# A change to a kernel

A Trainium2 kernel in raw Bass for eight cores. Each change is traced through the code before it is run; then its result is given, and at the end why.

## The inputs

From the reference program:

~~~python
kernel_name = 'mk_seq_preln_d1_jaxref_1024_8910de'
def setup_inputs(seed: int = 0):
    np.random.seed(seed)
    _w = jnp.asarray
    def _L0_attn_setup():
        import math
        import jax, jax.numpy as jnp
        import numpy as np
        N_HEADS = 16
        D_EMBED = 1024
        key = jax.random.key(seed)
        ks = jax.random.split(key, 5)
        b, l, d = (2, 2048, D_EMBED)
        return {'x': jax.random.normal(ks[0], (b, l, d), dtype=jnp.float32), 'w_in': jax.random.normal(ks[1], (3 * d, d), dtype=jnp.float32) * 0.02, 'b_in': jax.random.normal(ks[2], (3 * d,), dtype=jnp.float32) * 0.02, 'w_out': jax.random.normal(ks[3], (d, d), dtype=jnp.float32) * 0.02, 'b_out': jax.random.normal(ks[4], (d,), dtype=jnp.float32) * 0.02}
    _L0_attn_in = _L0_attn_setup()
    def _L0_ffn_setup():
        import jax, jax.numpy as jnp
        import numpy as np
        DIM = 1024
        def _reference_tuple_inner(x, W_r, W_k, W_v, mu_r, mu_k):
            B, T, C = x.shape
            x_prev = jnp.concatenate([jnp.zeros((B, 1, C), x.dtype), x[:, :-1, :]], axis=1)
            xr = mu_r * x + (1.0 - mu_r) * x_prev
            xk = mu_k * x + (1.0 - mu_k) * x_prev
            r = jax.nn.sigmoid(jnp.einsum('btc,dc->btd', xr, W_r))
            k = jnp.einsum('btc,dc->btd', xk, W_k)
            k_act = jnp.square(jax.nn.relu(k))
            out = r * jnp.einsum('btc,dc->btd', k_act, W_v)
            new_state = x[:, -1, :]
            return (out, new_state)
        key = jax.random.key(seed)
        ks = jax.random.split(key, 6)
        B, T, C = (8, 2048, DIM)
        x = jax.random.normal(ks[0], (B, T, C), dtype=jnp.float32)
        s = 1.0 / np.sqrt(C)
        W_r = jax.random.uniform(ks[1], (C, C), jnp.float32, -s, s)
        W_k = jax.random.uniform(ks[2], (C, C), jnp.float32, -s, s)
        W_v = jax.random.uniform(ks[3], (C, C), jnp.float32, -s, s)
        mu_r = jax.random.uniform(ks[4], (C,), jnp.float32)
        mu_k = jax.random.uniform(ks[5], (C,), jnp.float32)
        return {'x': x, 'W_r': W_r, 'W_k': W_k, 'W_v': W_v, 'mu_r': mu_r, 'mu_k': mu_k}
    _L0_ffn_in = _L0_ffn_setup()
    _d = {
        "L0_attn_x": _L0_attn_in["x"],
        "L0_attn_w_in": _L0_attn_in["w_in"],
        "L0_attn_b_in": _L0_attn_in["b_in"],
        "L0_attn_w_out": _L0_attn_in["w_out"],
        "L0_attn_b_out": _L0_attn_in["b_out"],
        "L0_ffn_W_r": _L0_ffn_in["W_r"],
        "L0_ffn_W_k": _L0_ffn_in["W_k"],
        "L0_ffn_W_v": _L0_ffn_in["W_v"],
        "L0_ffn_mu_r": _L0_ffn_in["mu_r"],
        "L0_ffn_mu_k": _L0_ffn_in["mu_k"],
    }
    _x0 = _d["L0_attn_x"]
    _d["L0_attn_x"] = jax.random.normal(jax.random.fold_in(jax.random.key(seed), 1), (16, 2048, 1024), dtype=_x0.dtype)
    del _x0
    return _d
~~~

## The kernel

This version passes the check below. Parts that the changes do not touch are left out, as marked.

~~~python
import numpy as np
import ml_dtypes
import concourse.bass as bass
import concourse.mybir as mybir
from concourse.bass_utils import run_bass_kernel_spmd
from contextlib import ExitStack
F32 = mybir.dt.float32
BF16 = mybir.dt.bfloat16
AF = mybir.ActivationFunctionType
OP = mybir.AluOpType
NH, DH, C, T = 16, 64, 1024, 2048
NCH = 8
NSEQ = 2
NWIN = 8
BIG = 3.0e38
EPS = 1e-5
RT_HALF = 0.7071067811865476
WIDX = {m: 2 * i for i, m in enumerate(("K", "Q", "V", "O", "F", "R", "G"))}
CAST_ORDER = (4, 5, 6, 7, 0, 8, 9, 10, 12, 11, 13, 2, 3, 1)
N_DIRECT = 4
HX, HR = 2, 3
HEAD = 12
def k_slot(s, c):
    return c if s == 0 else (8 + c if c < 4 else c - 4)
def pair_no(w, d, lt):
    return 32 * w + (4 * d + lt if w < 7 else 8 * lt + d)
def pair_of(p):
    w, i = p // 32, p % 32
    return (w, i // 4, i % 4) if w < 7 else (w, i % 8, i // 8)
def window_groups(w):
    at = {i: [] for i in range(64)}
    between = {i: [] for i in range(64)}
    def put(i, *item):
        at[i].append(item)
    def mid(i, *item):
        between[i].append(item)
    if w == 0:
# ... lines 38 to 52 left out
            if t + 6 < 16:
                put(3 * t + 6, "xl", 22 + t)
    if w > 0:
        post_groups(put, mid, w - 1, {4: 6, 7: 0}.get(w, 2))
        if w < 7 and w != 4:
            for d in range(8):
                put(56 + d, "grp", "Q", w + 1, d, 0)
# ... lines 60 to 87 left out
        elif w in (5, 6):
            put(8, "hT", (w - 1) % 2, 1, w - 3, w)
    if w < 7:
        for lt in range(4):
            put((60 if w == 4 else 58) + lt, "xload", w, lt)
    else:
        last_block(put)
    return at, between
def last_block(put):
    for half in range(2):
        for lt in range(4):
            put(18 + 4 * half + lt, "grp", "V", 7, half, lt)
    for lt in range(3):
        put((20, 36, 52)[lt], "alpha", 7, lt)
        put((36, 38, 53)[lt], "vmul", 7, lt)
    for lt in range(4):
        put((50, 51, 53, 54)[lt], "xload", 7, lt)
    for lt in range(3):
        for half in range(2):
            put(54 + 2 * lt + half, "grp", "O", 7, half, lt)
        for half in range(2):
            put(57 + 2 * lt, "stat", "ln2", 7, lt, half)
        put(57 + 2 * lt, "ln2", 7, lt)
        if lt < 2:
            put(59 + 2 * lt, "norm", "ln2", 7, lt)
    put(62, "mixk", 7, 0)
def last_stages(add):
    add(("norm", "ln2", 7, 2))
    add(("alpha", 7, 3))
    add(("vmul", 7, 3))
    add(("mixr", 7, 0))
    add(("mixk", 7, 2))
    add(("mixk", 7, 1))
    for half in range(2):
        add(("grp", "O", 7, half, 3))
    add(("grp", "R", 7, 0, 0))
    for half in range(2):
        add(("stat", "ln2", 7, 3, half))
    add(("ln2", 7, 3))
    add(("norm", "ln2", 7, 3))
    add(("mixr", 7, 1))
    add(("mixr", 7, 2))
    add(("mixk", 7, 3))
    add(("mixr", 7, 3))
    add(("grp", "R", 7, 1, 0))
    for part in range(2):
        for c in range(8):
            add(("grp", "F", 7, c, part))
    for lt in range(1, 4):
        for half in range(2):
            add(("grp", "R", 7, half, lt))
    for half in range(2):
        for lt in range(4):
            add(("grp", "G", 7, half, lt))
def post_groups(put, mid, w, late):
    put(1, "recip", w)
    mid(2, "alpha", w)
    for half in range(2):
        for lt in range(4):
            put(4 * half + lt, "grp", "V", w, half, lt)
    for lt in range(4):
        for half in range(2):
            put(10 + 2 * lt + half, "grp", "O", w, half, lt)
            put(12 + 2 * lt + half, "stat", "ln2", w, lt, half)
        mid(14 + 2 * lt, "ln2", w, lt)
        put(15 + 2 * lt, "norm", "ln2", w, lt)
    turn = {0: 20, 1: 20, 3: 24}.get(w, 18)
    for lt in range(4):
        put(max(turn, (18, 20, 20, 21)[lt]), "mixk", w, lt)
    for lt in range(4):
        put(27 + late + 2 * lt, "mixr", w, lt)
    for c in range(8):
        put(30 + late + c, "grp", "F", w, c, 0)
    for half in range(2):
        for lt in range(4):
            r_at = 38 + lt if half == 0 else (46, 47, 49, 51)[lt]
            g_at = 42 + lt if half == 0 else (48, 50, 52, 53)[lt]
            put(r_at + late, "grp", "R", w, half, lt)
            put(g_at + late, "grp", "G", w, half, lt)
            put(g_at + late + (1 if w == 6 and half == 1 else 3), "store", w, half, lt)
def build_order():
    order = [("xl", n) for n in range(HEAD)]
    pend = []
    def add(item):
        if item[0] == "grp":
            while pend:
                order.append(("ev",) + pend.pop(0))
            order.append(item)
            pend.append(item[1:])
        else:
            order.append(item)
    for n in range(18):
        if n < 16:
            for half in range(2):
                order.append(("stat", "ln1", n, half))
            order.append(("ln1", n))
        if 1 <= n < 17:
            order.append(("norm", "ln1", n - 1))
            if n - 1 + HEAD < 16:
                order.append(("xl", n - 1 + HEAD))
        if n >= 2:
            order.append(("turn", n - 2))
            for at, g in ((5, ("K", 0, 0, 0)), (7, ("Q", 0, 0, 0)), (9, ("K", 0, 0, 1)),
                          (12, ("K", 0, 0, 2)), (15, ("K", 0, 0, 3))):
                if n - 2 == at:
                    add(("grp",) + g)
    for w in range(NWIN):
        at, between = window_groups(w)
        for i in range(64):
            p, mh = 32 * w + i // 2, i % 2
            order.append(("score", p, mh))
            while pend:
                order.append(("ev",) + pend.pop(0))
            for item in between[i]:
                order.append(item)
            order.append(("rowb", p, mh))
            if mh == 0 and p > 0:
                order.append(("exp", 2 * p - 1))
            if mh == 1:
                order.append(("exp", 2 * p))
            if w > 0 and not any(item[0] == "grp" for item in at[i]):
                order.append(("fill", p))
            for item in at[i]:
                add(item)
    while pend:
        order.append(("ev",) + pend.pop(0))
    order.append(("exp", 511))
    last_stages(add)
    while pend:
        order.append(("ev",) + pend.pop(0))
    return order
IN_ROWS = {("R", 1): 3, ("F", 0): 4, ("F", 1): 5, ("G", 0): 6}
def row_place(r):
    if r < 64:
        return r % 3
    return (3, 1, 2, 0)[r % 4] if r < 496 else (1, 2, 0)[(r - 496) % 3]
def row_of(loc):
    i = (3, row_place(509), row_place(510), row_place(511))[loc - 3]
    return i, max(r for r in range(512) if row_place(r) == i)
def group_weight(kind, a, b, c):
    if kind in ("K", "Q"):
        return WIDX[kind] + b // 4
    if kind == "F":
        return WIDX[kind] + b // 4
    return WIDX[kind] + b
def group_block(kind, a, b, c):
    if kind == "K":
        return (a, c)
    return (a // 4, a % 4)
def plan():
    order = build_order()
    gno, wslot, loads = {}, {}, []
# ... lines 240 to 243 left out
    hwait, hready = {}, {}
    mixwait = {}
    for item in order:
        if item[0] == "grp":
# ... lines 248 to 277 left out
            hcount[buf] += 1
            hbuf[(s, b)] = [buf, hcount[buf]]
            hwait[item] = (pe_done[buf], hcount[buf])
        elif item[0] == "mixk":
            mixwait[item] = (pe_done[HX], pe_done[HR])
            for key in [k for k, v in hbuf.items() if v[0] in (HX, HR)]:
                del hbuf[key]
# ... lines 285 to 291 left out
    for item in order:
# ... lines 293 to 296 left out
            out.append(("wload", 1))
        if item == ("score", 2, 0):
            out.append(("wload", 2))
        if item == ("score", 251, 0):
            out.append(("wload", at_row[3]))
        if item == ("vmul", 7, 3):
            out.append(("wload", at_row[4]))
            out.append(("wload", at_row[5]))
        if item == ("norm", "ln2", 7, 3):
            out.append(("wload", at_row[6]))
            out.append(("wload", len(loads) - 1))
        if item[0] == "grp":
            g += 1
            for n in by_group.get(g, []):
                if n < len(loads) - 1:
                    out.append(("wload", n))
    return out, gno, wslot, loads, hwait, hready, mixwait
def build_program():
    nc = bass.Bass("TRN2", target_bir_lowering=False)
    x_in = nc.dram_tensor("x_in", [NSEQ, T, C], F32, kind="ExternalInput")
    wpk = nc.dram_tensor("wpk", [14, 128, 4096], F32, kind="ExternalInput")
    cols_in = nc.dram_tensor("cols_in", [128, 48], F32, kind="ExternalInput")
    ident_in = nc.dram_tensor("ident_in", [128, 128], BF16, kind="ExternalInput")
    out_tm = nc.dram_tensor("out_tm", [NSEQ, T, C], F32, kind="ExternalOutput")
    hscr = nc.dram_tensor("hscr", [NSEQ, T, C], BF16, kind="Internal")
    wscr = nc.dram_tensor("wscr", [14, 128, 4096], BF16, kind="Internal")
    bscr = nc.dram_tensor("bscr", [3, 2048], BF16, kind="Internal")
    ctx = ExitStack()
    A = ctx.enter_context
    def sb(name, cols, dt):
        return A(nc.sbuf_tensor(name, [128, cols], dt))
# ... lines 328 to 332 left out
    xkT, xrT = hts[HX], hts[HR]
    optT = sb("optT", 4096, BF16)
# ... lines 335 to 337 left out
    xr_ = xs[2:]
# ... lines 339 to 341 left out
    opb = sb("opb", 4 * 512, BF16)
    ident = sb("ident", 128, BF16)
# ... lines 344 to 352 left out
    alpha = sb("alpha", 128, F32)
# ... lines 354 to 358 left out
    sg = [A(nc.psum_tensor("sg%d" % i, [128, 1024], F32)) for i in range(3)]
    pacc = [A(nc.psum_tensor("pacc%d" % i, [128, 512], F32)) for i in range(2)]
    order, gno, wslot, loads, hwait, hready, mixwait = plan()
    def sem(name):
        return A(nc.semaphore(name))
# ... lines 364 to 371 left out
    s_d7 = sem("last_diff_made")
    s_m7 = sem("last_scaled_made")
    s_xk7 = sem("last_xk_made")
    s_xr7 = sem("last_xr_made")
    s_vp7 = sem("last_opt_made")
# ... lines 377 to 383 left out
    s_tr = [sem("h_turned%d" % i) for i in range(4)]
    s_hT = [sem("hT_loaded%d" % i) for i in range(4)]
    s_opt = [sem("opt_turned%d" % i) for i in range(4)]
    s_out = [sem("out_stored%d" % i) for i in range(4)]
    s_grp = sem("grp_done")
    BF = [sem("bank_free0"), sem("bank_free1")]
# ... lines 390 to 396 left out
    s_al = sem("alpha_step")
# ... lines 398 to 401 left out
    s_prev = sem("prev_made")
    s_d = sem("diff_made")
    s_m = sem("scaled_made")
    s_xk = sem("xk_made")
    s_xr = sem("xr_made")
    s_ka = sem("ka_made")
    s_fin = sem("sum_made")
    s_ini = sem("init_made")
    block = A(nc.Block())
    def ev(g):
        return BF[g % 2], g // 2 + 1
    norm_no, tr_cnt, st_cnt = {}, {}, {}
    ntr, nst = [0] * 4, [0] * 8
    hb_free, tr_of, st_of = {}, {}, {}
    for item in order:
        if item[0] in ("ln1", "ln2"):
# ... lines 418 to 427 left out
    for item in order:
# ... lines 429 to 439 left out
    def ln1_x(n):
        i, cnt = x_cnt[("xl", n)]
        return (head_x[i], s_head[i], 16 * cnt) if n < 16 else (xs[i][:, :], s_x[i], 16 * cnt)
    def row_buf(i):
        return x_ln[:, :] if i == 3 else srow[:, i * 2048:(i + 1) * 2048]
    def w_place(loc):
        return wbuf[:, loc * 4096:(loc + 1) * 4096] if loc < 3 else row_buf(row_of(loc)[0]).bitcast(BF16)
    def w_cols(label, m):
        o = (label[2] % 4) * 1024 + m * 128
        return w_place(wslot[label][0])[:, o:o + 128]
    def w_rows(label, m):
        return w_place(wslot[label][0])[:, m * 512:(m + 1) * 512]
    def s_full(r):
        return row_buf(row_place(r))
    def s_rows(r, mh):
        return s_full(r)[:, mh * 1024:(mh + 1) * 1024]
# ... lines 456 to 459 left out
    def turned(n):
        return sg[n % 3][:, 0:512].bitcast(BF16)
    def hb_tile(n):
        if 8 <= n < 32:
            return kb[:, 16384 + (n % 8) * 1024:16384 + (n % 8 + 1) * 1024]
        return hb[:, (n % 4) * 1024:(n % 4 + 1) * 1024]
    def tb(i):
        return tmp[:, i * 512:(i + 1) * 512]
    def tr(w, k):
        return tb(k % 4) if w < 6 else tb((k + 2) % 4)
    def h2(hf, lt, shift):
        o = 16 + lt * 128 + shift
        return h2T.rearrange("p (m c) -> p m c", m=8)[:, 4 * hf:4 * hf + 4, o:o + 128]
    def tile3(t, hf, lt):
        return t.rearrange("p (m c) -> p m c", m=8)[:, 4 * hf:4 * hf + 4, lt * 128:(lt + 1) * 128]
    def v7(k):
        return kb[:, 4 * 2048 + k * 1024:4 * 2048 + (k + 1) * 1024].bitcast(F32)
    def last_t(hf):
        return v7(3 + 4 * hf).rearrange("p (m c) -> p m c", m=4)
    def opt_of(w):
        return optT if w < 7 else hts[0]
    def f_cols(w, part):
        return (0, 512) if w < 7 else ((0, 384) if part == 0 else (384, 512))
    def tmix(w, hf):
        t = opb[:, hf * 1024:(hf + 1) * 1024].bitcast(F32) if w < 6 else tb(2 + hf)
        return t.rearrange("p (m c) -> p m c", m=4)
    def ob(w, k):
        return tb(k % 4) if w < 6 else tb(k % 2)
    def mu3(o, hf):
        return cols[:, o + 4 * hf:o + 4 * hf + 4].unsqueeze(2).to_broadcast([128, 4, 128])
    def fvt(i):
        return fv[:, i * 512:(i + 1) * 512]
    @block.tensor
    def _(e):
        done = 0
        for item in order:
            kind = item[0]
            if kind == "fill":
                w, d, lt = pair_of(item[1])
                e.wait_ge(*ev(done - 2))
                for m in range(6):
                    e.matmul(pacc[done % 2][:, :], ident[:, :], kb[:, k_slot(w // 4, d) * 2048:k_slot(w // 4, d) * 2048 + 512],
                             start=True, stop=True)
            elif kind == "score":
                _, p, mh = item
                w, d, lt = pair_of(p)
                if lt == 0:
                    need = [gno[("K", w // 4, d, 2 * mh)], gno[("K", w // 4, d, 2 * mh + 1)], gno[("Q", w, d, 0)]]
                    for g in need:
                        e.wait_ge(*ev(g))
                n = 2 * p + mh
                if n > 0:
# ... lines 512 to 535 left out
            elif kind == "grp":
# ... lines 537 to 555 left out
                elif what == "O":
                    e.wait_ge(s_opt[c], 32 * (a + 1))
                elif what == "F" and a < 7:
                    e.wait_ge(s_xk, 8 * (a + 1))
                elif what == "F":
                    e.wait_ge(s_xk, 60)
                    e.wait_ge(s_xk7, 2 * (c + 1))
                elif what == "R" and (a < 7 or c < 2):
                    e.wait_ge(s_xr, 8 * a + 2 * c + 2)
                elif what == "R":
                    e.wait_ge(s_xr7, 2 * (c - 1))
                elif what == "G":
                    e.wait_ge(s_ka, 8 * (a + 1) if a < 7 else 72)
                if g >= 2:
                    e.wait_ge(*ev(g - 2))
                f0, f1 = f_cols(a, c) if what == "F" else (0, 512)
                po = pacc[g % 2][:, 0:f1 - f0]
# ... lines 573 to 578 left out
                for m in range(8):
# ... lines 580 to 586 left out
                    mm = e.matmul(po, lhs, rhs, start=(m == 0 and what not in ("V", "O")), stop=(m == 7))
                mm.then_inc(s_grp, 1)
    @block.vector
    def _(e):
        for item in order:
            kind = item[0]
            if kind in ("score", "rowb"):
                _, p, mh = item
                n = 2 * p + mh
                for ab in ((0,) if kind == "score" else (1,)):
# ... lines 597 to 607 left out
                    else:
                        e.wait_ge(s_row, 4 * p + ab + 1)
                        e.tensor_scalar(s_rows(r, 1), src, 1.0, nm[:, (r % 4) * 2:(r % 4) * 2 + 1],
                                        op0=OP.mult, op1=OP.min, accum_out=col).then_inc(s_row, 1)
            elif kind == "stat":
                tile, half = item[1:-1], item[-1]
# ... lines 614 to 619 left out
                else:
# ... lines 621 to 623 left out
                    else:
                        e.wait_ge(*ev(gno[("O", w, half, lt)]))
                    src = xr_[lt]
                if n >= 4 and half == 0:
# ... lines 628 to 637 left out
                e.wait_ge(s_turn, n + 1)
                e.tensor_copy(hts[n // 4].rearrange("p (m c) -> p m c", m=8)[:, :, (n % 4) * 128:(n % 4 + 1) * 128],
                              turned(n).rearrange("p (m c) -> p m c", m=8)).then_inc(s_tv, 1)
            elif kind == "mixk" and item[1] == 7 and item[2] >= 2:
                _, w, lt = item
                e.wait_ge(s_prev, w + 1)
                e.wait_ge(s_grp, max(mixwait[item]) + 1)
                for t in range(lt - 1, lt + 1):
                    e.wait_ge(s_tr[t], 16 * tr_of[norm_no[("ln2", w, t)]])
                k = 2 * (lt - 2)
                for hf in range(2):
                    e.tensor_tensor(tile3(xrT, hf, lt), h2(hf, lt, 0), h2(hf, lt, -1), op=OP.subtract).then_inc(s_d7, 1)
                for hf in range(2):
                    e.wait_ge(s_d7, k + hf + 1)
                    if lt == 2:
                        e.wait_ge(s_vp7, 2)
                    else:
                        e.wait_ge(s_xr7, hf + 1)
                    e.tensor_tensor(last_t(hf), tile3(xrT, hf, lt), mu3(16, hf), op=OP.mult).then_inc(s_m7, 1)
                for hf in range(2):
                    e.wait_ge(s_m7, 2 * k + hf + 1)
                    e.tensor_tensor(tile3(xkT, hf, lt), last_t(hf), h2(hf, lt, -1), op=OP.add).then_inc(s_xk7, 1)
            elif kind == "mixr" and item[1] == 7 and item[2] >= 2:
                _, w, lt = item
                k = 2 * (lt - 2)
                for hf in range(2):
                    e.wait_ge(s_xk7, k + hf + 1)
                    e.tensor_tensor(last_t(hf), tile3(xrT, hf, lt), mu3(24, hf), op=OP.mult).then_inc(s_m7, 1)
                for hf in range(2):
                    e.wait_ge(s_m7, 2 * k + 2 + hf + 1)
                    e.tensor_tensor(tile3(xrT, hf, lt), last_t(hf), h2(hf, lt, -1), op=OP.add).then_inc(s_xr7, 1)
            elif kind == "vmul" and item[2] == 3:
                e.wait_ge(s_al, 22)
                for half in range(2):
                    e.wait_ge(*ev(gno[("V", 7, half, 3)]))
                    if half == 0:
                        for j in range(4):
                            e.wait_ge(s_opt[j], 32 * 8 if j < 3 else 32 * 7)
                    al = alpha[:, 64 + 48 + 8 * half:64 + 48 + 8 * half + 8]
                    t3 = v7(4 * half + 3).rearrange("p (h d) -> p h d", h=8)
                    o3 = opb[:, (2 + half) * 512:(3 + half) * 512].rearrange("p (h d) -> p h d", h=8)
                    e.tensor_tensor(o3, t3, al.unsqueeze(2).to_broadcast([128, 8, 64]), op=OP.mult).then_inc(s_vp7, 1)
            elif kind == "alpha" and item[1] == 7:
                lt = item[2]
                e.wait_ge(s_exp, 448 + 16 * (lt + 1))
                if lt == 0:
                    e.wait_ge(s_vp, 48)
                zo = 64 + 16 * lt
                e.reciprocal(rz[:, 16 * lt:16 * lt + 16], zb[:, zo:zo + 16]).then_inc(s_al, 1)
                e.wait_ge(s_al, 14 + 2 * lt + 1)
                e.tensor_tensor(alpha[:, zo:zo + 16], zb[:, zo:zo + 16], rz[:, 16 * lt:16 * lt + 16],
                                op=OP.mult).then_inc(s_al, 1)
            elif kind == "recip":
                w = item[1]
                e.wait_ge(s_exp, 64 * (w + 1))
                e.reciprocal(rz[:, :], zb[:, (w % 2) * 64:(w % 2) * 64 + 64]).then_inc(s_al, 1)
            elif kind == "alpha":
                w = item[1]
                if w >= 2:
                    e.wait_ge(s_vp, 8 * (w - 1))
                z = zb[:, (w % 2) * 64:(w % 2) * 64 + 64]
                e.wait_ge(s_al, 2 * w + 1)
                e.tensor_tensor(alpha[:, (w % 2) * 64:(w % 2) * 64 + 64], z, rz[:, :],
                                op=OP.mult).then_inc(s_al, 1)
            elif kind == "ev":
                label = item[1:]
                what, a, b, c = label
                g = gno[label]
                if what == "O" and a == 7 and c == 3:
                    e.wait_ge(s_x[x_cnt[("xload", a, c)][0]], 16 * x_cnt[("xload", a, c)][1])
                    e.wait_ge(s_grp, g + 1)
                    xh = xr_[c][:, b * 512:(b + 1) * 512]
                    e.tensor_tensor(xh, pacc[g % 2][:, :], xh, op=OP.add).then_inc(BF[g % 2], 1)
                elif what == "G" and a == 7:
                    k = 4 * b + c
                    e.wait_ge(*ev(gno[("R", a, b, c)]))
                    e.wait_ge(s_grp, g + 1)
                    e.scalar_tensor_tensor(v7(k), v7(k), 1.0, pacc[g % 2][:, :],
                                           op0=OP.add, op1=OP.mult).then_inc(BF[g % 2], 1)
                    e.wait_ge(*ev(g))
                    xh = xr_[c][:, b * 512:(b + 1) * 512]
                    e.tensor_tensor(xh, v7(k), xh, op=OP.add).then_inc(s_fin7, 1)
    @block.scalar
    def _(e):
        e.wait_ge(s_const, 32)
        e.wait_ge(s_ini, 2)
        for item in order:
# ... lines 725 to 755 left out
            elif kind == "ev":
# ... lines 757 to 776 left out
                elif what == "V":
# ... lines 778 to 782 left out
                    elif a > 0:
                        e.wait_ge(s_fin, 8 * a)
                    e.wait_ge(s_grp, g + 1)
                    e.activation(tb(k % 4) if a < 7 else v7(k), pacc[g % 2][:, :], AF.Copy).then_inc(BF[g % 2], 1)
                elif what == "O" and (a < 7 or c < 3):
                    k = 2 * c + b
                    if k < 2 and a == 7:
                        e.wait_ge(s_fin, 56)
                    elif k < 4 and a < 6:
                        e.wait_ge(s_vp, 8 * a + k + 5)
                    elif k < 2:
                        e.wait_ge(s_vp, 8 * (a + 1))
                    else:
                        e.wait_ge(s_oa, 8 * a + k - (3 if a < 6 else 1))
                    e.wait_ge(s_grp, g + 1)
                    e.activation(ob(a, k), pacc[g % 2][:, :], AF.Copy).then_inc(BF[g % 2], 1)
                elif what == "F":
                    k = 8 * c + b
# ... lines 801 to 804 left out
                    else:
                        e.wait_ge(s_ka, 8 * a + k - (3 if a < 6 else 1))
                    e.wait_ge(s_grp, g + 1)
                    f0, f1 = f_cols(a, c)
                    e.activation(ob(a, k)[:, 0:f1 - f0], pacc[g % 2][:, 0:f1 - f0], AF.Relu,
                                 scale=RT_HALF).then_inc(BF[g % 2], 1)
                elif what == "G" and a < 7:
                    n = 8 * a + 4 * b + c
                    if n >= 2:
                        e.wait_ge(s_gu, n - 1)
                    e.wait_ge(s_grp, g + 1)
                    e.activation(fvt(n % 2), pacc[g % 2][:, :], AF.Copy).then_inc(BF[g % 2], 1)
                elif what == "R":
                    k = 4 * b + c
                    if a == 7 and c < 3:
                        e.wait_ge(s_vp, 62)
                    elif a == 7:
                        e.wait_ge(s_xr7, 4)
                    elif k >= 4:
                        e.wait_ge(s_fin, 8 * a + k - 3)
                    elif a < 6:
                        e.wait_ge(s_ka, 8 * a + k + 5)
                    else:
                        if k < 2:
                            e.wait_ge(s_xr, 8 * (a + 1))
                        e.wait_ge(s_ka, 8 * (a + 1))
                    e.wait_ge(s_grp, g + 1)
                    e.activation(tr(a, k) if a < 7 else v7(k), pacc[g % 2][:, :], AF.Tanh, scale=0.5).then_inc(BF[g % 2], 1)
    @block.gpsimd
    def _(e):
# ... lines 835 to 837 left out
        e.memset(half_neg[:, :], -0.5).then_inc(s_ini, 1)
        e.memset(bass.AP(h2T, 15, [[8 * 528, 128], [528, 8]]), 0.0).then_inc(s_prev, 1)
        e.wait_ge(s_const, 32)
        e.tensor_scalar(bq8[:, :], cols[:, 8:16], -0.125, None, op0=OP.mult).then_inc(s_ini, 1)
        for item in order:
            kind = item[0]
            if item == ("xl", 22):
# ... lines 845 to 847 left out
                for i in range(3):
                    part = bpart[:, 16 * i:16 * (i + 1)]
                    e.tensor_copy(part, rest).then_inc(s_bpart, 1)
                    e.wait_ge(s_bpart, 2 * i + 1)
                    if i < 2:
                        left = brest[:, 16 * i:16 * (i + 1)]
                        e.tensor_tensor(left, rest, part, op=OP.subtract).then_inc(s_bpart, 1)
                        e.wait_ge(s_bpart, 2 * i + 2)
                        rest = left
# ... lines 857 to 859 left out
            elif kind == "wload" and item[1] < N_DIRECT:
                q, i, g = loads[item[1]]
                if g >= 0:
                    e.wait_ge(s_grp, g + 1)
                e.dma_start(wbuf[:, i * 4096:(i + 1) * 4096], wpk[q, :, :]).then_inc(s_wd[i], 16)
            elif kind == "cast":
                q = item[1]
                e.dma_start(wscr[q, :, :], wpk[q, :, :]).then_inc(s_cast[q], 16)
            elif kind in ("ln1", "ln2"):
# ... lines 869 to 881 left out
                e.tensor_scalar(rs_t[:, 4 * j + 2:4 * j + 3], mv[:, 2 * j:2 * j + 1], rs_t[:, 4 * j + 1:4 * j + 2], -1.0,
                                op0=OP.mult, op1=OP.mult).then_inc(s_rstd, 1)
            elif kind == "vmul" and item[2] < 3:
                _, w, lt = item
                e.wait_ge(s_al, 14 + 2 * lt + 2)
                for half in range(2):
                    k, n = 4 * half + lt, 56 + 2 * lt + half
                    e.wait_ge(*ev(gno[("V", 7, half, lt)]))
                    if lt < 2:
                        e.wait_ge(s_opt[n % 4], 32 * 7)
                    else:
                        e.wait_ge(s_opt[0], 32 * 7 + 16 * (half + 1))
                    al = alpha[:, 64 + 16 * lt + 8 * half:64 + 16 * lt + 8 * half + 8]
                    t3 = v7(k).rearrange("p (h d) -> p h d", h=8)
                    o3 = opb[:, (n % 4) * 512:(n % 4 + 1) * 512].rearrange("p (h d) -> p h d", h=8)
                    e.tensor_tensor(o3, t3, al.unsqueeze(2).to_broadcast([128, 8, 64]),
                                    op=OP.mult).then_inc(s_vp, 1)
            elif kind == "mixk" and (item[1] < 7 or item[2] < 2):
                _, w, lt = item
                if w == 7 and lt == 0:
                    e.wait_ge(s_fin, 56)
                    e.wait_ge(s_prev, w + 1)
                    e.wait_ge(s_xr, 8 * w)
                elif lt == 0:
                    e.wait_ge(s_vp, 8 * (w + 1))
                    e.wait_ge(s_prev, w + 1)
                    if w > 0:
                        e.wait_ge(s_xr, 8 * w)
                if max(mixwait[item]) >= 0:
                    e.wait_ge(s_grp, max(mixwait[item]) + 1)
                e.wait_ge(s_tr[lt], 16 * tr_of[norm_no[("ln2", w, lt)]])
                for hf in range(2):
                    e.tensor_tensor(tile3(xrT, hf, lt), h2(hf, lt, 0), h2(hf, lt, -1), op=OP.subtract).then_inc(s_d, 1)
                for hf in range(2):
                    k = 8 * w + 2 * lt + hf
                    e.wait_ge(s_d, k + 1)
                    if lt == 0 and hf == 0 and w < 6:
                        for c in range(4):
                            e.wait_ge(s_opt[c], 32 * (w + 1))
                    if lt > 0 and w < 7:
                        e.wait_ge(s_xk, k - 1)
                    elif lt > 0:
                        e.wait_ge(s_xr, k - 1)
                    e.tensor_tensor(tmix(w, hf), tile3(xrT, hf, lt), mu3(16, hf), op=OP.mult).then_inc(s_m, 1)
                for hf in range(2):
                    k = 8 * w + 2 * lt + hf
                    e.wait_ge(s_m, 16 * w + (2 if w < 7 else 4) * lt + hf + 1)
                    e.tensor_tensor(tile3(xkT, hf, lt), tmix(w, hf), h2(hf, lt, -1), op=OP.add).then_inc(s_xk, 1)
            elif kind == "mixr" and (item[1] < 7 or item[2] < 2):
                _, w, lt = item
                for hf in range(2):
                    k = 8 * w + 2 * lt + hf
                    if w == 7:
                        e.wait_ge(s_xk, k + 1)
                    elif lt > 0:
                        e.wait_ge(s_xr, k - 1)
                    else:
                        e.wait_ge(s_xk, 8 * w + 7 + hf)
                    e.tensor_tensor(tmix(w, hf), tile3(xrT, hf, lt), mu3(24, hf), op=OP.mult).then_inc(s_m, 1)
                for hf in range(2):
                    e.wait_ge(s_m, 16 * w + (8 + 2 * lt if w < 7 else 2 + 4 * lt) + hf + 1)
                    e.tensor_tensor(tile3(xrT, hf, lt), tmix(w, hf), h2(hf, lt, -1), op=OP.add).then_inc(s_xr, 1)
                if lt == 3:
                    e.wait_ge(s_xr, 8 * (w + 1))
                    first = bass.AP(h2T, 15, [[8 * 528, 128], [528, 8]])
                    if w % 4 == 3:
                        e.memset(first, 0.0).then_inc(s_prev, 1)
                    else:
                        e.tensor_copy(first, bass.AP(h2T, 527, [[8 * 528, 128], [528, 8]])).then_inc(s_prev, 1)
            elif kind == "ev":
                label = item[1:]
                what, a, b, c = label
                g = gno[label]
                if what == "V" and a < 7:
                    k = 4 * b + c
                    if k == 0:
                        e.wait_ge(s_al, 2 * a + 2)
                        if a > 0:
                            e.wait_ge(s_xr, 8 * a)
                    e.wait_ge(*ev(g))
                    n = 8 * a + k
                    if n >= 4:
                        pn = n - 4
                        e.wait_ge(s_opt[pn % 4], 16 * (2 * (pn // 8) + (pn % 8) // 4 + 1))
                    al = alpha[:, (a % 2) * 64 + c * 16 + 8 * b:(a % 2) * 64 + c * 16 + 8 * b + 8]
                    t3 = tb(k % 4).rearrange("p (h d) -> p h d", h=8)
                    o3 = opb[:, (n % 4) * 512:(n % 4 + 1) * 512].rearrange("p (h d) -> p h d", h=8)
                    e.tensor_tensor(o3, t3, al.unsqueeze(2).to_broadcast([128, 8, 64]),
                                    op=OP.mult).then_inc(s_vp, 1)
                elif what == "O" and (a < 7 or c < 3):
                    if b == 0:
                        e.wait_ge(s_x[x_cnt[("xload", a, c)][0]], 16 * x_cnt[("xload", a, c)][1])
                    e.wait_ge(*ev(g))
                    xh = xr_[c][:, b * 512:(b + 1) * 512]
                    e.tensor_tensor(xh, ob(a, 2 * c + b), xh, op=OP.add).then_inc(s_oa, 1)
                elif what == "F":
                    e.wait_ge(*ev(g))
                    if b == 0 and c == 0:
                        e.wait_ge(s_grp, gno[("O", a, 1, 3) if a < 7 else ("G", 6, 1, 3)] + 1)
                    f0, f1 = f_cols(a, c)
                    t = ob(a, 8 * c + b)[:, 0:f1 - f0]
                    e.tensor_tensor(optT[:, b * 512 + f0:b * 512 + f1], t, t, op=OP.mult).then_inc(s_ka, 1)
                elif what == "G" and a < 7:
                    k = 4 * b + c
                    e.wait_ge(*ev(gno[("R", a, b, c)]))
                    e.wait_ge(*ev(g))
                    xh = xr_[c][:, b * 512:(b + 1) * 512]
                    n = 8 * a + k
                    e.tensor_tensor(tr(a, k), tr(a, k), fvt(n % 2), op=OP.mult).then_inc(s_gm, 1)
                    e.tensor_tensor(xh, xh, fvt(n % 2), op=OP.add).then_inc(s_gu, 1)
                    e.wait_ge(s_gm, n + 1)
                    e.wait_ge(s_gu, n + 1)
                    e.tensor_tensor(xh, tr(a, k), xh, op=OP.add).then_inc(s_fin, 1)
    @block.sync
    def _(e):
        e.dma_start(cols[:, :], cols_in[:, :]).then_inc(s_const, 16)
        e.dma_start(ident[:, :], ident_in[:, :]).then_inc(s_const, 16)
        for item in order:
            kind = item[0]
# ... lines 1001 to 1102 left out
def _halves(MT):
    return [MT[:, h * 512:(h + 1) * 512].reshape(8, 128, 512).transpose(1, 0, 2).reshape(128, 4096)
            for h in range(2)]
# ... lines 1106 to 1116 left out
        for h, half in enumerate(_halves(m.T)):
# ... lines 1118 to 1128 left out
def kernel(**inputs):
    x = np.asarray(inputs["L0_attn_x"], np.float32)
    shared = _host_prep(inputs)
    nc = build_program()
    in_maps = []
    for core in range(8):
        m = dict(shared)
        m["x_in"] = np.ascontiguousarray(x[core * NSEQ:(core + 1) * NSEQ])
        in_maps.append(m)
    res = run_bass_kernel_spmd(nc, in_maps, core_ids=list(range(8)))
    return np.concatenate([r["out_tm"] for r in res.results], axis=0).astype(np.float32)
# ... lines 1140 to 1143 left out
~~~

## The check

Each version is built for the chip and then run in the instruction-level simulator with its race detector on. The run must end, and the outputs must be finite and agree with the reference within bounds. A version can fail by a data race, a semaphore race, a deadlock, NaN or inf, wrong values, a read of memory that it has not written, or a refusal by the build. The simulator fills memory that was never written with NaN and refuses most reads of bytes that still belong to an earlier tile.

## Change 1, to the kernel above

~~~diff
--- before.py
+++ after.py
@@ -53,7 +53,7 @@
             if t + 6 < 16:
                 put(3 * t + 6, "xl", 22 + t)
     if w > 0:
-        post_groups(put, mid, w - 1, {4: 6, 7: 0}.get(w, 2))
+        post_groups(put, mid, w - 1, {4: 6, 7: 1}.get(w, 2))
         if w < 7 and w != 4:
             for d in range(8):
                 put(56 + d, "grp", "Q", w + 1, d, 0)
@@ -91,54 +91,66 @@
         for lt in range(4):
             put((60 if w == 4 else 58) + lt, "xload", w, lt)
     else:
-        last_block(put)
+        last_block(put, mid)
     return at, between
-def last_block(put):
+def last_block(put, mid):
     for half in range(2):
         for lt in range(4):
-            put(18 + 4 * half + lt, "grp", "V", 7, half, lt)
+            put(22 + 4 * half + lt, "grp", "V", 7, half, lt)
     for lt in range(3):
-        put((20, 36, 52)[lt], "alpha", 7, lt)
-        put((36, 38, 53)[lt], "vmul", 7, lt)
+        put((20, 36, 51)[lt], "alpha", 7, lt)
+        put((48, 50, 53)[lt], "vmul", 7, lt)
     for lt in range(4):
-        put((50, 51, 53, 54)[lt], "xload", 7, lt)
+        put((52, 54, 56, 57)[lt], "xload", 7, lt)
     for lt in range(3):
         for half in range(2):
-            put(54 + 2 * lt + half, "grp", "O", 7, half, lt)
-        for half in range(2):
-            put(57 + 2 * lt, "stat", "ln2", 7, lt, half)
-        put(57 + 2 * lt, "ln2", 7, lt)
+            put(55 + 2 * lt + half, "grp", "O", 7, half, lt)
+            put(57 + 2 * lt + half, "stat", "ln2", 7, lt, half)
         if lt < 2:
-            put(59 + 2 * lt, "norm", "ln2", 7, lt)
-    put(62, "mixk", 7, 0)
+            mid(59 + 2 * lt, "ln2", 7, lt)
+            put(60 + 2 * lt, "norm", "ln2", 7, lt)
+    put(63, "ln2", 7, 2)
+    put(63, "mixk", 7, 0)
 def last_stages(add):
+    add(("warm", 70))
     add(("norm", "ln2", 7, 2))
+    add(("mixk", 7, 1, 0))
     add(("alpha", 7, 3))
     add(("vmul", 7, 3))
+    add(("mixk", 7, 1, 1))
+    add(("mixr", 7, 1))
     add(("mixr", 7, 0))
-    add(("mixk", 7, 2))
-    add(("mixk", 7, 1))
+    for c in range(4):
+        add(("grp", "F", 7, c, 0))
     for half in range(2):
         add(("grp", "O", 7, half, 3))
-    add(("grp", "R", 7, 0, 0))
+    add(("grp", "F", 7, 4, 0))
     for half in range(2):
         add(("stat", "ln2", 7, 3, half))
     add(("ln2", 7, 3))
+    for c in range(5, 8):
+        add(("grp", "F", 7, c, 0))
+    add(("mixk", 7, 2, 0))
+    add(("mixk", 7, 2, 1))
+    add(("mixr", 7, 2))
+    add(("grp", "R", 7, 0, 0))
     add(("norm", "ln2", 7, 3))
-    add(("mixr", 7, 1))
-    add(("mixr", 7, 2))
-    add(("mixk", 7, 3))
+    add(("grp", "R", 7, 1, 0))
+    for half in range(2):
+        add(("grp", "R", 7, half, 1))
+    add(("mixk", 7, 3, 0))
+    add(("mixk", 7, 3, 1))
+    for lt in range(2):
+        for half in range(2):
+            add(("grp", "G", 7, half, lt))
+    add(("grp", "F", 7, 0, 1))
     add(("mixr", 7, 3))
-    add(("grp", "R", 7, 1, 0))
-    for part in range(2):
-        for c in range(8):
-            add(("grp", "F", 7, c, part))
-    for lt in range(1, 4):
-        for half in range(2):
-            add(("grp", "R", 7, half, lt))
-    for half in range(2):
-        for lt in range(4):
-            add(("grp", "G", 7, half, lt))
+    for c in range(1, 8):
+        add(("grp", "F", 7, c, 1))
+    for kind in ("R", "G"):
+        for lt in range(2, 4):
+            for half in range(2):
+                add(("grp", kind, 7, half, lt))
 def post_groups(put, mid, w, late):
     put(1, "recip", w)
     mid(2, "alpha", w)
@@ -164,7 +176,7 @@
             g_at = 42 + lt if half == 0 else (48, 50, 52, 53)[lt]
             put(r_at + late, "grp", "R", w, half, lt)
             put(g_at + late, "grp", "G", w, half, lt)
-            put(g_at + late + (1 if w == 6 and half == 1 else 3), "store", w, half, lt)
+            put(g_at + late + (2 if w == 6 and half == 1 else 3), "store", w, half, lt)
 def build_order():
     order = [("xl", n) for n in range(HEAD)]
     pend = []
@@ -216,7 +228,7 @@
     while pend:
         order.append(("ev",) + pend.pop(0))
     return order
-IN_ROWS = {("R", 1): 3, ("F", 0): 4, ("F", 1): 5, ("G", 0): 6}
+IN_ROWS = {("O", 1): 3, ("R", 0): 4, ("R", 1): 5, ("G", 0): 6}
 def row_place(r):
     if r < 64:
         return r % 3
@@ -278,7 +290,7 @@
             hcount[buf] += 1
             hbuf[(s, b)] = [buf, hcount[buf]]
             hwait[item] = (pe_done[buf], hcount[buf])
-        elif item[0] == "mixk":
+        elif item[0] == "mixk" and len(item) == 3:
             mixwait[item] = (pe_done[HX], pe_done[HR])
             for key in [k for k, v in hbuf.items() if v[0] in (HX, HR)]:
                 del hbuf[key]
@@ -297,19 +309,17 @@
             out.append(("wload", 1))
         if item == ("score", 2, 0):
             out.append(("wload", 2))
-        if item == ("score", 251, 0):
+        if item == ("score", 249, 0):
             out.append(("wload", at_row[3]))
-        if item == ("vmul", 7, 3):
+        if item == ("norm", "ln2", 7, 2):
             out.append(("wload", at_row[4]))
             out.append(("wload", at_row[5]))
-        if item == ("norm", "ln2", 7, 3):
+        if item == ("vmul", 7, 3):
             out.append(("wload", at_row[6]))
-            out.append(("wload", len(loads) - 1))
         if item[0] == "grp":
             g += 1
             for n in by_group.get(g, []):
-                if n < len(loads) - 1:
-                    out.append(("wload", n))
+                out.append(("wload", n))
     return out, gno, wslot, loads, hwait, hready, mixwait
 def build_program():
     nc = bass.Bass("TRN2", target_bir_lowering=False)
@@ -475,11 +485,11 @@
     def v7(k):
         return kb[:, 4 * 2048 + k * 1024:4 * 2048 + (k + 1) * 1024].bitcast(F32)
     def last_t(hf):
-        return v7(3 + 4 * hf).rearrange("p (m c) -> p m c", m=4)
+        return fvt(hf).rearrange("p (m c) -> p m c", m=4)
     def opt_of(w):
         return optT if w < 7 else hts[0]
     def f_cols(w, part):
-        return (0, 512) if w < 7 else ((0, 384) if part == 0 else (384, 512))
+        return (0, 512) if w < 7 else (256 * part, 256 * part + 256)
     def tmix(w, hf):
         t = opb[:, hf * 1024:(hf + 1) * 1024].bitcast(F32) if w < 6 else tb(2 + hf)
         return t.rearrange("p (m c) -> p m c", m=4)
@@ -500,6 +510,10 @@
                 for m in range(6):
                     e.matmul(pacc[done % 2][:, :], ident[:, :], kb[:, k_slot(w // 4, d) * 2048:k_slot(w // 4, d) * 2048 + 512],
                              start=True, stop=True)
+            elif kind == "warm":
+                e.wait_ge(*ev(done - 2))
+                for m in range(item[1]):
+                    e.matmul(pacc[done % 2][:, 0:128], ident[:, :], ident[:, :], start=True, stop=True)
             elif kind == "score":
                 _, p, mh = item
                 w, d, lt = pair_of(p)
@@ -558,14 +572,14 @@
                 elif what == "F" and a < 7:
                     e.wait_ge(s_xk, 8 * (a + 1))
                 elif what == "F":
-                    e.wait_ge(s_xk, 60)
-                    e.wait_ge(s_xk7, 2 * (c + 1))
-                elif what == "R" and (a < 7 or c < 2):
+                    e.wait_ge(s_xk, 58)
+                    e.wait_ge(s_xk7, 2 + 4 * c)
+                elif what == "R" and (a < 7 or c < 1):
                     e.wait_ge(s_xr, 8 * a + 2 * c + 2)
                 elif what == "R":
-                    e.wait_ge(s_xr7, 2 * (c - 1))
+                    e.wait_ge(s_xr7, 2 * c)
                 elif what == "G":
-                    e.wait_ge(s_ka, 8 * (a + 1) if a < 7 else 72)
+                    e.wait_ge(s_ka, 8 * (a + 1) if a < 7 or c < 2 else 72)
                 if g >= 2:
                     e.wait_ge(*ev(g - 2))
                 f0, f1 = f_cols(a, c) if what == "F" else (0, 512)
@@ -638,45 +652,31 @@
                 e.wait_ge(s_turn, n + 1)
                 e.tensor_copy(hts[n // 4].rearrange("p (m c) -> p m c", m=8)[:, :, (n % 4) * 128:(n % 4 + 1) * 128],
                               turned(n).rearrange("p (m c) -> p m c", m=8)).then_inc(s_tv, 1)
-            elif kind == "mixk" and item[1] == 7 and item[2] >= 2:
+            elif kind == "mixk" and item[1] == 7 and item[2] >= 1:
+                _, w, lt, hf = item
+                k = 2 * (lt - 1) + hf
+                if hf == 0:
+                    e.wait_ge(s_prev, w + 1)
+                    e.wait_ge(s_fin, 56)
+                    e.wait_ge(s_grp, max(mixwait[("mixk", 7, 0)]) + 1)
+                    for t in range(lt - 1, lt + 1):
+                        e.wait_ge(s_tr[t], 16 * tr_of[norm_no[("ln2", w, t)]])
+                e.tensor_tensor(tile3(xrT, hf, lt), h2(hf, lt, 0), h2(hf, lt, -1), op=OP.subtract).then_inc(s_d7, 1)
+                e.wait_ge(s_d7, k + 1)
+                if lt > 1:
+                    e.wait_ge(s_xr7, k - 1)
+                e.tensor_tensor(last_t(hf), tile3(xrT, hf, lt), mu3(16, hf), op=OP.mult).then_inc(s_m7, 1)
+                e.wait_ge(s_m7, 4 * (lt - 1) + hf + 1)
+                e.tensor_tensor(tile3(xkT, hf, lt), last_t(hf), h2(hf, lt, -1), op=OP.add).then_inc(s_xk7, 1)
+            elif kind == "mixr" and item[1] == 7 and item[2] >= 1:
                 _, w, lt = item
-                e.wait_ge(s_prev, w + 1)
-                e.wait_ge(s_grp, max(mixwait[item]) + 1)
-                for t in range(lt - 1, lt + 1):
-                    e.wait_ge(s_tr[t], 16 * tr_of[norm_no[("ln2", w, t)]])
-                k = 2 * (lt - 2)
-                for hf in range(2):
-                    e.tensor_tensor(tile3(xrT, hf, lt), h2(hf, lt, 0), h2(hf, lt, -1), op=OP.subtract).then_inc(s_d7, 1)
-                for hf in range(2):
-                    e.wait_ge(s_d7, k + hf + 1)
-                    if lt == 2:
-                        e.wait_ge(s_vp7, 2)
-                    else:
-                        e.wait_ge(s_xr7, hf + 1)
-                    e.tensor_tensor(last_t(hf), tile3(xrT, hf, lt), mu3(16, hf), op=OP.mult).then_inc(s_m7, 1)
-                for hf in range(2):
-                    e.wait_ge(s_m7, 2 * k + hf + 1)
-                    e.tensor_tensor(tile3(xkT, hf, lt), last_t(hf), h2(hf, lt, -1), op=OP.add).then_inc(s_xk7, 1)
-            elif kind == "mixr" and item[1] == 7 and item[2] >= 2:
-                _, w, lt = item
-                k = 2 * (lt - 2)
+                k = 2 * (lt - 1)
                 for hf in range(2):
                     e.wait_ge(s_xk7, k + hf + 1)
                     e.tensor_tensor(last_t(hf), tile3(xrT, hf, lt), mu3(24, hf), op=OP.mult).then_inc(s_m7, 1)
                 for hf in range(2):
                     e.wait_ge(s_m7, 2 * k + 2 + hf + 1)
                     e.tensor_tensor(tile3(xrT, hf, lt), last_t(hf), h2(hf, lt, -1), op=OP.add).then_inc(s_xr7, 1)
-            elif kind == "vmul" and item[2] == 3:
-                e.wait_ge(s_al, 22)
-                for half in range(2):
-                    e.wait_ge(*ev(gno[("V", 7, half, 3)]))
-                    if half == 0:
-                        for j in range(4):
-                            e.wait_ge(s_opt[j], 32 * 8 if j < 3 else 32 * 7)
-                    al = alpha[:, 64 + 48 + 8 * half:64 + 48 + 8 * half + 8]
-                    t3 = v7(4 * half + 3).rearrange("p (h d) -> p h d", h=8)
-                    o3 = opb[:, (2 + half) * 512:(3 + half) * 512].rearrange("p (h d) -> p h d", h=8)
-                    e.tensor_tensor(o3, t3, al.unsqueeze(2).to_broadcast([128, 8, 64]), op=OP.mult).then_inc(s_vp7, 1)
             elif kind == "alpha" and item[1] == 7:
                 lt = item[2]
                 e.wait_ge(s_exp, 448 + 16 * (lt + 1))
@@ -708,6 +708,12 @@
                     e.wait_ge(s_grp, g + 1)
                     xh = xr_[c][:, b * 512:(b + 1) * 512]
                     e.tensor_tensor(xh, pacc[g % 2][:, :], xh, op=OP.add).then_inc(BF[g % 2], 1)
+                elif what == "G" and a == 6 and b == 1:
+                    k = 4 * b + c
+                    e.wait_ge(*ev(gno[("R", a, b, c)]))
+                    e.wait_ge(s_grp, g + 1)
+                    e.scalar_tensor_tensor(tr(a, k), tr(a, k), 1.0, pacc[g % 2][:, :],
+                                           op0=OP.add, op1=OP.mult).then_inc(BF[g % 2], 1)
                 elif what == "G" and a == 7:
                     k = 4 * b + c
                     e.wait_ge(*ev(gno[("R", a, b, c)]))
@@ -808,7 +814,14 @@
                     f0, f1 = f_cols(a, c)
                     e.activation(ob(a, k)[:, 0:f1 - f0], pacc[g % 2][:, 0:f1 - f0], AF.Relu,
                                  scale=RT_HALF).then_inc(BF[g % 2], 1)
-                elif what == "G" and a < 7:
+                    if a == 7:
+                        if k == 0:
+                            e.wait_ge(s_ka, 56)
+                            e.wait_ge(s_grp, gno[("G", 6, 1, 3)] + 1)
+                        e.wait_ge(*ev(g))
+                        e.activation(optT[:, b * 512 + f0:b * 512 + f1], ob(a, k)[:, 0:f1 - f0],
+                                     AF.Square).then_inc(s_ka, 1)
+                elif what == "G" and (a < 6 or (a == 6 and b == 0)):
                     n = 8 * a + 4 * b + c
                     if n >= 2:
                         e.wait_ge(s_gu, n - 1)
@@ -819,7 +832,7 @@
                     if a == 7 and c < 3:
                         e.wait_ge(s_vp, 62)
                     elif a == 7:
-                        e.wait_ge(s_xr7, 4)
+                        e.wait_ge(s_vp7, 2)
                     elif k >= 4:
                         e.wait_ge(s_fin, 8 * a + k - 3)
                     elif a < 6:
@@ -890,13 +903,24 @@
                     if lt < 2:
                         e.wait_ge(s_opt[n % 4], 32 * 7)
                     else:
-                        e.wait_ge(s_opt[0], 32 * 7 + 16 * (half + 1))
+                        e.wait_ge(s_opt[0], 32 * 8)
                     al = alpha[:, 64 + 16 * lt + 8 * half:64 + 16 * lt + 8 * half + 8]
                     t3 = v7(k).rearrange("p (h d) -> p h d", h=8)
                     o3 = opb[:, (n % 4) * 512:(n % 4 + 1) * 512].rearrange("p (h d) -> p h d", h=8)
                     e.tensor_tensor(o3, t3, al.unsqueeze(2).to_broadcast([128, 8, 64]),
                                     op=OP.mult).then_inc(s_vp, 1)
-            elif kind == "mixk" and (item[1] < 7 or item[2] < 2):
+            elif kind == "vmul" and item[2] == 3:
+                e.wait_ge(s_al, 22)
+                for half in range(2):
+                    e.wait_ge(*ev(gno[("V", 7, half, 3)]))
+                    if half == 0:
+                        for j in range(4):
+                            e.wait_ge(s_opt[j], 32 * 8 if j < 3 else 32 * 7)
+                    al = alpha[:, 64 + 48 + 8 * half:64 + 48 + 8 * half + 8]
+                    t3 = v7(4 * half + 3).rearrange("p (h d) -> p h d", h=8)
+                    o3 = opb[:, (2 + half) * 512:(3 + half) * 512].rearrange("p (h d) -> p h d", h=8)
+                    e.tensor_tensor(o3, t3, al.unsqueeze(2).to_broadcast([128, 8, 64]), op=OP.mult).then_inc(s_vp7, 1)
+            elif kind == "mixk" and (item[1] < 7 or item[2] < 1):
                 _, w, lt = item
                 if w == 7 and lt == 0:
                     e.wait_ge(s_fin, 56)
@@ -927,7 +951,7 @@
                     k = 8 * w + 2 * lt + hf
                     e.wait_ge(s_m, 16 * w + (2 if w < 7 else 4) * lt + hf + 1)
                     e.tensor_tensor(tile3(xkT, hf, lt), tmix(w, hf), h2(hf, lt, -1), op=OP.add).then_inc(s_xk, 1)
-            elif kind == "mixr" and (item[1] < 7 or item[2] < 2):
+            elif kind == "mixr" and (item[1] < 7 or item[2] < 1):
                 _, w, lt = item
                 for hf in range(2):
                     k = 8 * w + 2 * lt + hf
@@ -974,13 +998,18 @@
                     e.wait_ge(*ev(g))
                     xh = xr_[c][:, b * 512:(b + 1) * 512]
                     e.tensor_tensor(xh, ob(a, 2 * c + b), xh, op=OP.add).then_inc(s_oa, 1)
-                elif what == "F":
+                elif what == "F" and a < 7:
                     e.wait_ge(*ev(g))
                     if b == 0 and c == 0:
                         e.wait_ge(s_grp, gno[("O", a, 1, 3) if a < 7 else ("G", 6, 1, 3)] + 1)
                     f0, f1 = f_cols(a, c)
                     t = ob(a, 8 * c + b)[:, 0:f1 - f0]
                     e.tensor_tensor(optT[:, b * 512 + f0:b * 512 + f1], t, t, op=OP.mult).then_inc(s_ka, 1)
+                elif what == "G" and a == 6 and b == 1:
+                    k = 4 * b + c
+                    e.wait_ge(*ev(g))
+                    xh = xr_[c][:, b * 512:(b + 1) * 512]
+                    e.tensor_tensor(xh, tr(a, k), xh, op=OP.add).then_inc(s_fin, 1)
                 elif what == "G" and a < 7:
                     k = 4 * b + c
                     e.wait_ge(*ev(gno[("R", a, b, c)]))
~~~

### Trace

1. Hunks in order.
- `window_groups`: `late` for window 7 goes 0 to 1, and `last_block` takes `mid`. V, alpha, vmul, xload, O, stat, ln2, norm and mixk of window 7 move.
- `last_stages`: new order, split `mixk` items of length four, a `warm` item, and G before F part 1.
- Store offset of window 6 half 1: 1 becomes 2.
- `IN_ROWS`: O1, R0, R1 and G0 now sit in locs 3 to 6. `plan` changes its mixk key and wload positions.
- `last_t` moves from `v7` to `fvt`; `f_cols` becomes 256/256.
- PE: `warm`; new waits for F, R and G.
- DVE: mixk/mixr lt 1 to 3; vmul 3 leaves; eviction of G 6 half 1 arrives.
- ACT: Square into `optT` for window 7; G 6 half 1 leaves; R waits `s_vp7`.
- GpSimd: vmul 3 arrives; vmul 2 waits 256; mixk/mixr 7 keep only lt 0; F 7 leaves; short form for G 6 half 1.

2. Slots of window 7 with late=1. F6 lies at 31..38, R6 half 0 at 39..42, G6 half 0 at 43..46, R6 half 1 at 47, 48, 50, 52, and G6 half 1 at 49, 51, 53, 54. V7 at 22..29 and O7 at 55..60 do not collide. Stores of half 1 land at 51, 53, 55, 56, and xloads follow at 52, 54, 56, 57. A group's eviction is emitted at the next score, so the eviction of G(6,1,3) precedes slot 56. The order closes.

3. Does stat see O's sum? O(7,0,0) at 55 is evicted at 56 and stat is at 57; O(7,1,2) at 60 is evicted at 61 and its stat is at 62. `mid(59)` puts ln2 after stat at 58 and before norm at 60. For lt 2, ln2 at 63 follows stat, and norm opens the tail after `warm`. alpha lt 2 at 51 needs s_exp 448+48=496, that is exp 495; exp 495 is emitted at slot 48. Closed.

4. `warm` waits `ev(done - 2)` and writes `pacc[done % 2][:, 0:128]`. That bank's last group is done-2, so its reader has finished. Later matmuls are on the same engine, whose matmuls the Trainium skill's TensorE page says start and end in program order. `ident` is bf16 on both sides. Closed.

5. Split mixk counts. lt=1: k=0,1; s_d7 1,2; s_m7 waits 1,2; s_xk7 reaches 2. mixr 1: k=0, s_xk7 waits 1,2, s_m7 waits 3,4, s_xr7 reaches 2. lt=2: s_m7 waits 5,6, and before overwriting `last_t(hf)` it waits s_xr7 1,2. lt=3: s_m7 waits 9,10, s_xr7 waits 3,4; mixr 3 ends at s_m7 12, s_xr7 6, s_xk7 6. All counts agree.

6. Is `fvt` free for `last_t`? ACT writes it for G 6 half 0 only, n=48..51, and GpSimd's final use precedes s_fin 52. mixk hf 0 waits `s_fin, 56`. The old `v7(3)`, `v7(7)` conflict with vmul 3 disappears with the move. Closed.

7. xrT and xkT columns of lt 1 are written by DVE. Window 6's PE readers are covered by `max(mixwait[("mixk", 7, 0)]) + 1`, whose length-three key still exists. GpSimd's own mixr 6 accesses are covered by `s_prev` 8, which is 1 initial plus one for each of windows 0..6, each after s_xr 8(w+1). h2T's neighbour column is covered by both s_tr waits. Closed.

8. PE waits. GpSimd lt 0 raises s_xk and s_xr to 58, matching `s_xk, 58` and 8*7+2=58. F part 0 reads xkT columns 0..255, lt 0 and 1: s_xk7 2. Part 1 reads lt 2 and 3: 2+4=6. R lt 1..3 wait s_xr7 2, 4, 6. G lt 0 and 1 read optT columns 0..255 and wait s_ka 64=56+8; lt 2 and 3 wait 72. All reachable.

9. Could s_ka be met by the wrong engine? ACT's k=0 Square waits `s_ka, 56` and the last G6 group, so GpSimd's increments and every optT reader of window 6 come first. Square also waits `ev(g)`, its own Relu's completion. Relu k=2 into `tb(0)` waits s_ka 57, when Square 0 has read it. Waits for k<2 are partly in lines left out; the buffer reuse against O 7 rests there. O 7 increments s_oa six times before and after the change.

10. G 6 half 1. DVE waits R's eviction and s_grp, then rewrites `tr(6,k)` in place with one PSUM tensor input, legal for VectorE. It raises BF, and GpSimd waits `ev(g)` before adding from SBUF, so GpSimd touches no PSUM. R k=4..7 wait s_fin 49..52, freeing tb(2), tb(3), tb(0), tb(1) of k=0..3. Total s_fin is still 56. s_gu stops at 52, and ACT's printed waits stop at n-1=50. Closed.

11. vmul 3 on GpSimd: s_al reaches 14+8=22. It reads `v7(3)`, `v7(7)`, writes opb quarters 2 and 3, and waits s_opt 256 for j<3. vmul 2 now waits the whole 256, which both DMAs of lt 0 supply. R's ACT write of v7(3), v7(7) waits `s_vp7, 2`; other R waits `s_vp, 62`=56+6. Closed.

12. Is there a cycle in the tail? DVE: mixk 1 half 0, alpha 3, mixk 1 half 1, mixr 1. GpSimd has mixk 7 0 before vmul 3. PE runs F c=0..3, which need only these, then O 7 3, which needs vmul 3 and its transpose. ACT squares F part 0 before the first G. DVE reaches mixk 3 after norm 3, which follows O 7 3's stat. G evictions need R evictions, already earlier on ACT. mixr 3 follows those G evictions on DVE and needs only s_xk7. No cycle is visible.

13. Weights. Loc 3 is x_ln, whose last row is 492; loading at score 249 is row 498 in order. Locs 4 to 6 belong to rows 509, 510, 511; their loads come after the exps in the order. The eviction choice among the three wbuf slots and the sync waits lie in left-out lines; G1 now loads through `by_group`. No contradiction is printed.

14. Window 7 output order: G evictions now go (half 0, lt 0), (half 1, lt 0), and so on, while `s_fin7` rises by one each. A store that waits 4b+c+1 could be early unless an earlier wait of its engine covers it; the store code is left out, so this stays an open risk, not a finding.

15. No printed line yields a failure. The riskiest new access is ACT's write of `optT` while window 6 could still read it; `e.wait_ge(s_grp, gno[("G", 6, 1, 3)] + 1)` closes it. The forecast is a pass, with the unseen store counting as the main doubt and a data race as the likeliest alternative.

Verdict before the run: it passes the check (chance of passing: 70 in 100).

### Result

The version passed the check.

## Why change 1 passed

A near version failed with a semaphore race:

~~~text
SemaphoreRace: Pool (I-17231) waits for semaphore $173 opt_turned0 >= 240, which can be met by SP (I-18176) (incremented it to 240) and also by SP (I-18178) (incremented it to 256): on hardware the wait may pass after either.
~~~

From that version to this one:

~~~diff
--- before.py
+++ after.py
@@ -904,5 +904,5 @@
                         e.wait_ge(s_opt[n % 4], 32 * 7)
                     else:
-                        e.wait_ge(s_opt[0], 32 * 7 + 16 * (half + 1))
+                        e.wait_ge(s_opt[0], 32 * 8)
                     al = alpha[:, 64 + 16 * lt + 8 * half:64 + 16 * lt + 8 * half + 8]
                     t3 = v7(k).rearrange("p (h d) -> p h d", h=8)
~~~

The easiest place to break was the reuse of `opb` by window 7's third V product. There lt 0 writes n = 56 and 57, quarters 0 and 1, and lt 2 writes n = 60 and 61, the same two quarters. Both transposes of lt 0 raise `s_opt[0]`, from 32*7 = 224 to 240 and then 256.

The near version asks `32 * 7 + 16 * (half + 1)`, so its half 0 asks 240. The message reports exactly that: Pool's wait for `opt_turned0 >= 240` can be met by one SP increment to 240 and by another to 256. The 240 was meant to stand for half 0's transpose, but it does not identify it. The Trainium skill's DMA page gives the mechanism: two transfers in flight on one semaphore can fill an intermediate count together, so quarter 0 could be rewritten while still being read (not run).

`e.wait_ge(s_opt[0], 32 * 8)` asks the full total for both halves. Only both transposes complete make 256, and no later transfer on that semaphore is shown by the counts. Both lt 0 products come earlier on Pool, so the wait can be met.

The kernel before the change has the 240 expression too and passes; what ordered it there is not printed. Change 1 moves the lt 0 and lt 1 products to slots 48 and 50, nearer lt 2 at 53, which likely exposed it.

On a chip. No chip run of this version is shown, and a pass in the simulator leaves that open.

The trace in hindsight. The forecast was right. Step 11 holds the deciding line, "vmul 2 now waits the whole 256, which both DMAs of lt 0 supply", but it does not say why 240 would be ambiguous, and step 15 names the `optT` write as the riskiest access instead. Recounted, one phrase is too broad: step 1's "G before F part 1" holds only for the G groups of lt 0 and 1, since those of lt 2 and 3 come after F part 1, as step 8's wait for 72 requires.

The pass settles, for the simulator, step 14's store order, step 12's cycle question, step 9's unseen waits for k<2 and step 13's weight placement. Steps 9, 13 and 14 rested on left-out lines, as they say; step 12 also relies on the unprinted norm and transpose handling.

To carry over. When a change brings closer a buffer's reuse guarded by a semaphore that two DMAs share, check whether any wait asks for the count between them; unless the waiter is already ordered after the first DMA, or the second DMA's increment is ordered after that wait or after the first DMA's increment, only the total of both identifies what has landed.
